# A change to a kernel

A Trainium2 kernel in Tile for eight cores. Each change is traced through the code before it is run; then its result is given, and at the end why.

## The inputs

From the reference program:

~~~python
kernel_name = 'mk_xattn_ffn_d1_seqx_r8_0e5efb'
~~~

The reference program's inputs, by name, type and shape, before any split over the cores:

~~~text
x: bfloat16 [16, 128, 256]
ctx_2048: bfloat16 [16, 128, 256]
mask_Bx1x2048_fk1: bfloat16 [16, 1, 256]
L0_xattn_Wq: bfloat16 [128, 128]
L0_xattn_bq: bfloat16 [128]
L0_xattn_Wk: bfloat16 [128, 128]
L0_xattn_bk: bfloat16 [128]
L0_xattn_Wv: bfloat16 [128, 128]
L0_xattn_bv: bfloat16 [128]
L0_ffn_w_norm: bfloat16 [256]
L0_ffn_w_gv: bfloat16 [2048, 256]
L0_ffn_w_out: bfloat16 [256, 1024]
~~~

## The kernel

This version passes the check below.

~~~python
import math
import concourse.bass as bass
import concourse.tile as tile
from concourse import mybir
BF = mybir.dt.bfloat16
F16 = mybir.dt.float16
F32 = mybir.dt.float32
ALU = mybir.AluOpType
ACTF = mybir.ActivationFunctionType
AX = mybir.AxisListType
CORES = ("core_a", "core_b", "hbm")
ALL = [list(range(8))]
EPS = 1e-5
MAGIC = 1536.0
ISQ = 1.0 / math.sqrt(8.0)
def input_shard_spec():
    return {
        "x": (CORES, None, None),
        "ctx_2048": (CORES, None, None),
        "mask_Bx1x2048_fk1": (CORES, None, None),
        "L0_ffn_w_gv": (CORES, None),
        "L0_ffn_w_out": (None, CORES),
    }
def kernel(tc, ins, outs):
    nc = tc.nc
    out = outs[0]
    from concourse.masks import make_identity
    with (
        tc.sbuf_pool(name="const", bufs=1) as cp,
        tc.sbuf_pool(name="work", bufs=2) as wp,
        tc.sbuf_pool(name="exps", bufs=6) as ep,
        tc.psum_pool(name="pbig", bufs=2) as pb,
        tc.psum_pool(name="pmm", bufs=4) as pm,
    ):
        x_sb = cp.tile([128, 2, 256], BF, name="x_sb")
        c_sb = cp.tile([128, 2, 256], BF, name="c_sb")
        wq = cp.tile([128, 128], BF, name="wq")
        wk = cp.tile([128, 128], BF, name="wk")
        wv = cp.tile([128, 128], BF, name="wv")
        bq = cp.tile([128, 1], BF, name="bq")
        bk = cp.tile([128, 1], BF, name="bk")
        bv = cp.tile([128, 128], BF, name="bv")
        ms = cp.tile([128, 2, 2], BF, name="ms")
        wn = cp.tile([128, 256], BF, name="wn")
        wgv = cp.tile([128, 2, 256], BF, name="wgv")
        wo = cp.tile([128, 2, 128], BF, name="wo")
        nc.sync.dma_start(out=x_sb[:], in_=ins["x"][:, :, :].rearrange("b c t -> c b t"))
        nc.scalar.dma_start(out=c_sb[:], in_=ins["ctx_2048"][:, :, :].rearrange("b c t -> c b t"))
        nc.sync.dma_start(out=wk[:], in_=ins["L0_xattn_Wk"][:, :])
        nc.scalar.dma_start(out=wq[:], in_=ins["L0_xattn_Wq"][:, :])
        nc.sync.dma_start(out=wv[:], in_=ins["L0_xattn_Wv"][:, :])
        nc.sync.dma_start(out=bq[:], in_=ins["L0_xattn_bq"][:].rearrange("(p o) -> p o", o=1))
        nc.sync.dma_start(out=bk[:], in_=ins["L0_xattn_bk"][:].rearrange("(p o) -> p o", o=1))
        nc.sync.dma_start(out=ms[:], in_=ins["mask_Bx1x2048_fk1"][:, 0, :].rearrange("b (k p) -> p b k", p=128))
        nc.gpsimd.dma_start(out=wgv[:], in_=ins["L0_ffn_w_gv"][:, :].rearrange("(k p) d -> p k d", p=128))
        nc.gpsimd.dma_start(out=wo[:], in_=ins["L0_ffn_w_out"][:, :].rearrange("(k p) h -> p k h", p=128))
        nc.sync.dma_start(out=bv[:], in_=ins["L0_xattn_bv"][:].partition_broadcast(128))
        nc.sync.dma_start(out=wn[:], in_=ins["L0_ffn_w_norm"][:].partition_broadcast(128))
        ident = cp.tile([128, 128], BF, name="ident")
        make_identity(nc, ident[:])
        ident16 = cp.tile([128, 128], F16, name="ident16")
        nc.vector.tensor_copy(ident16[:], ident[:])
        ones = cp.tile([128, 128], F32, name="ones")
        nc.vector.memset(ones[:], 1.0)
        mjf = cp.tile([128, 4], F32, name="mjf")
        nc.vector.reduce_sum(
            mjf[:], ident[:].rearrange("p (g j d) -> p j g d", g=4, j=4), axis=AX.XY
        )
        pw = cp.tile([128, 4], F32, name="pw")
        nc.vector.memset(pw[:], -0.5)
        nc.vector.memset(pw[:, 1:2], 0.5)
        wT = cp.tile([128, 3, 128], BF, name="wT")
        pt = pm.tile([128, 3, 128], BF, name="pt", tag="mm")
        for i, w in enumerate((wk, wq, wv)):
            nc.tensor.transpose(pt[:, i, :], w[:], ident[:])
        nc.scalar.copy(wT[:], pt[:])
        wkT, wqT, wvT = wT[:, 0, :], wT[:, 1, :], wT[:, 2, :]
        st = cp.tile([128, 2, 6], F32, name="st")
        mv = cp.tile([128, 2, 2], F32, name="mv")
        for b in range(2):
            nc.vector.bn_stats(st[:, b, :], x_sb[:, b, :])
            nc.vector.bn_aggr(mv[:, b, :], st[:, b, :])
        vps = cp.tile([128, 2], F32, name="vps")
        nc.vector.tensor_scalar(vps[:], mv[:, :, 1], EPS, None, ALU.add)
        rst = cp.tile([128, 2], F32, name="rst")
        nc.gpsimd.tensor_tensor(rst[:], vps[:], pw[:, 2:4], ALU.pow)
        xn = cp.tile([128, 2, 256], F16, name="xn")
        for b in range(2):
            nc.vector.tensor_scalar(xn[:, b, :], x_sb[:, b, :], mv[:, b, 0:1], rst[:, b : b + 1], ALU.subtract, ALU.mult)
        k_sb = cp.tile([128, 2, 256], F16, name="k_sb")
        q_sb = cp.tile([128, 2, 256], F16, name="q_sb")
        qm = cp.tile([128, 2, 4, 256], F16, name="qm")
        v_sb = cp.tile([128, 2, 2, 16, 9], F16, name="v_sb")
        pk = pm.tile([128, 2, 256], F32, name="pk", tag="mm")
        nc.tensor.matmul(pk[:], wkT, c_sb[:], start=True, stop=True)
        bk32 = cp.tile([128, 1], F32, name="bk32")
        nc.gpsimd.tensor_copy(bk32[:], bk[:])
        nc.scalar.activation(k_sb[:], pk[:], ACTF.Identity, bias=bk32[:], scale=1.0)
        pv = pm.tile([128, 2, 2, 128], F32, name="pv", tag="mm")
        for b in range(2):
            for k in range(2):
                nc.tensor.matmul(pv[:, b, k, :], c_sb[:, b, k * 128 : k * 128 + 128], wvT, start=True, stop=True)
        vt = cp.tile([128, 2, 2, 128], F32, name="vt")
        for b in range(2):
            nc.vector.tensor_tensor(vt[:, b], pv[:, b], bv[:].unsqueeze(1).broadcast_to([128, 2, 128]), ALU.add)
        ms32 = cp.tile([128, 2, 2], F32, name="ms32")
        nc.gpsimd.tensor_copy(ms32[:], ms[:])
        for b in range(2):
            for k in range(2):
                nc.vector.tensor_scalar(
                    v_sb[:, b, k, :, 0:8], vt[:, b, k, :].rearrange("p (h d) -> p h d", h=16),
                    ms32[:, b, k : k + 1], None, ALU.mult)
        nc.gpsimd.tensor_copy(v_sb[:, :, :, :, 8], ms32[:].unsqueeze(3).broadcast_to([128, 2, 2, 16]))
        pq = pm.tile([128, 2, 256], F32, name="pq", tag="mm")
        nc.tensor.matmul(pq[:], wqT, xn[:], start=True, stop=True)
        for b in range(2):
            nc.vector.tensor_scalar(q_sb[:, b, :], pq[:, b, :], bq[:], None, ALU.add)
            for j in range(4):
                nc.vector.tensor_scalar(qm[:, b, j, :], q_sb[:, b, :], mjf[:, j : j + 1], None, ALU.mult)
        wsum = cp.tile([128, 2], F32, name="wsum")
        nc.vector.tensor_reduce(wsum[:, 0:1], wgv[:].rearrange("p a b -> p (a b)"), axis=AX.X, op=ALU.add, apply_absolute_value=True)
        nc.vector.tensor_reduce(wsum[:, 1:2], wo[:].rearrange("p a b -> p (a b)"), axis=AX.X, op=ALU.add, apply_absolute_value=True)
        wsall = cp.tile([128, 8, 2], F32, name="wsall")
        with tc.collective(replica_groups=ALL, shared_outs=[wsall[:]], sems=1) as cc:
            (recv,) = cc.sems
            n = cc.remote_dma_broadcast_einops(wsall[:], wsum[:], remote_sem=recv, repeat="R p f -> S p R f")
            cc.wait_inc(recv, n, acquire=[wsall[:]])
        pw6 = pm.tile([128, 6, 128], BF, name="pw6", tag="mm")
        for d in range(2):
            for k in range(2):
                nc.tensor.transpose(pw6[:, 2 * d + k, :], wgv[:, k, d * 128 : d * 128 + 128], ident[:])
        for k in range(2):
            nc.tensor.transpose(pw6[:, 4 + k, :], wo[:, k, :], ident[:])
        wraw = cp.tile([128, 768], BF, name="wraw")
        nc.vector.tensor_copy(wraw[:], pw6[:].rearrange("p a b -> p (a b)"))
        psum_ws = pm.tile([128, 16], F32, name="psum_ws", tag="mm")
        nc.tensor.matmul(psum_ws[:], ones[:], wsall[:].rearrange("p r f -> p (r f)"), start=True, stop=True)
        tot = cp.tile([128, 2], F32, name="tot")
        nc.vector.reduce_sum(tot[:], psum_ws[:].rearrange("p (r f) -> p f r", f=2), axis=AX.X)
        mw = cp.tile([128, 2], F32, name="mw")
        nc.vector.tensor_scalar(mw[:, 0:1], tot[:, 0:1], 1.0 / (2048 * 256), EPS, ALU.mult, ALU.max)
        nc.vector.tensor_scalar(mw[:, 1:2], tot[:, 1:2], 1.0 / (1024 * 256), EPS, ALU.mult, ALU.max)
        thr = cp.tile([128, 2], F32, name="thr")
        nthr = cp.tile([128, 2], F32, name="nthr")
        nc.vector.tensor_scalar(thr[:], mw[:], 0.5, None, ALU.mult)
        nc.vector.tensor_scalar(nthr[:], mw[:], -0.5, None, ALU.mult)
        wneg = cp.tile([128, 768], BF, name="wneg")
        wqt = cp.tile([128, 768], BF, name="wqt")
        for i, (lo, hi) in enumerate(((0, 512), (512, 768))):
            nc.vector.tensor_scalar(wneg[:, lo:hi], wraw[:, lo:hi], nthr[:, i : i + 1], -1.0, ALU.is_lt, ALU.mult)
            nc.vector.scalar_tensor_tensor(wqt[:, lo:hi], wraw[:, lo:hi], thr[:, i : i + 1], wneg[:, lo:hi], ALU.is_gt, ALU.add)
        wall = cp.tile([128, 8, 768], BF, name="wall")
        with tc.collective(replica_groups=ALL, shared_outs=[wall[:]], sems=1) as cc:
            (recv,) = cc.sems
            n = cc.remote_dma_broadcast_einops(wall[:], wqt[:], remote_sem=recv, repeat="R p f -> S p R f")
            cc.wait_inc(recv, n, acquire=[wall[:]])
        o_all = [cp.tile([128, 8, 256], BF, name=f"o_all{b}") for b in range(2)]
        def attention(b):
            po = pm.tile([128, 2, 16, 9], F32, name="po", tag="mm")
            for jp in range(2):
                for gp in range(2):
                    es = []
                    for k in range(2):
                        ps = pb.tile([128, 2, 2, 256], F32, name="ps", tag="big")
                        for gi in range(2):
                            r = 32 * (2 * gp + gi)
                            nc.tensor.matmul(
                                ps[:, gi], k_sb[r : r + 32, b, k * 128 : k * 128 + 128],
                                qm[r : r + 32, b, 2 * jp : 2 * jp + 2, :], start=True, stop=True,
                                tile_position=(r, 0))
                        e = ep.tile([128, 2, 2, 256], BF, name="e", tag="e")
                        nc.scalar.activation(e[:], ps[:], ACTF.Exp, scale=ISQ)
                        es.append(e)
                    for gi in range(2):
                        for ji in range(2):
                            h = 4 * (2 * gp + gi) + 2 * jp + ji
                            for t in range(2):
                                for k in range(2):
                                    nc.tensor.matmul(
                                        po[:, t, h, :], es[k][:, gi, ji, t * 128 : t * 128 + 128],
                                        v_sb[:, b, k, h, :], start=(k == 0), stop=(k == 1))
            den = wp.tile([128, 2, 16], F32, name="den")
            nc.vector.tensor_scalar(den[:], po[:, :, :, 8], 1e-30, None, ALU.max)
            rden = wp.tile([128, 2, 16], F32, name="rden")
            nc.vector.reciprocal(rden[:], den[:])
            at = wp.tile([128, 2, 128], F16, name="at")
            for t in range(2):
                nc.vector.scalar_tensor_tensor(
                    at[:, t, :].rearrange("p (h d) -> p h d", h=16), po[:, t, :, 0:8], ms32[:, b, t : t + 1],
                    rden[:, t, :].unsqueeze(2).broadcast_to([128, 16, 8]), ALU.mult, ALU.mult)
            pa = pm.tile([128, 2, 128], F16, name="pa", tag="mm")
            for t in range(2):
                nc.tensor.transpose(pa[:, t, :], at[:, t, :], ident16[:])
            x1 = wp.tile([128, 256], F32, name="x1")
            nc.vector.tensor_tensor(x1[:], pa[:].rearrange("p a b -> p (a b)"), x_sb[:, b, :], ALU.add)
            return x1
        def ffn(b, x1):
            st2 = wp.tile([128, 6], F32, name="st2")
            mv2 = wp.tile([128, 2], F32, name="mv2")
            nc.vector.bn_stats(st2[:], x1[:])
            nc.vector.bn_aggr(mv2[:], st2[:])
            xw = wp.tile([128, 256], F32, name="xw")
            nc.vector.scalar_tensor_tensor(xw[:], x1[:], mv2[:, 0:1], wn[:], ALU.subtract, ALU.mult)
            z = wp.tile([128, 3], F32, name="z")
            nc.vector.tensor_scalar(z[:, 0:2], mv2[:, 1:2].broadcast_to([128, 2]), 1.0 + EPS, EPS * EPS, ALU.mult, ALU.add)
            nc.vector.tensor_scalar(z[:, 2:3], mv2[:, 1:2], EPS, None, ALU.add)
            p3 = wp.tile([128, 3], F32, name="p3")
            nc.gpsimd.tensor_tensor(p3[:], z[:], pw[:, 0:3], ALU.pow)
            mx = wp.tile([128, 1], F32, name="mx")
            nc.vector.tensor_reduce(mx[:], xw[:], axis=AX.X, op=ALU.max, apply_absolute_value=True)
            fl = wp.tile([128, 1], F32, name="fl")
            nc.gpsimd.tensor_scalar(fl[:], p3[:, 1:2], EPS, None, ALU.mult)
            mh = wp.tile([128, 1], F32, name="mh")
            nc.vector.tensor_scalar(mh[:], mx[:], fl[:], 1.0 / 127.0, ALU.max, ALU.mult)
            ch = wp.tile([128, 1], F32, name="ch")
            nc.vector.reciprocal(ch[:], mh[:])
            q16 = wp.tile([128, 2, 128], F16, name="q16")
            nc.vector.tensor_scalar(q16[:].rearrange("p a b -> p (a b)"), xw[:], ch[:], MAGIC, ALU.mult, ALU.add)
            pqt = pm.tile([128, 2, 128], F16, name="pqt", tag="mm")
            for d in range(2):
                nc.tensor.transpose(pqt[:, d, :], q16[:, d, :], ident16[:])
            qT = wp.tile([128, 2, 128], BF, name="qT")
            nc.vector.tensor_scalar(qT[:], pqt[:], MAGIC, None, ALU.subtract)
            a = wp.tile([128, 1], F32, name="a")
            nc.vector.tensor_scalar(a[:], mh[:], p3[:, 0:1], mw[:, 0:1], ALU.mult, ALU.mult)
            ah = wp.tile([128, 1], F32, name="ah")
            nc.vector.tensor_scalar(ah[:], a[:], 0.5, None, ALU.mult)
            ha2 = wp.tile([128, 1], F32, name="ha2")
            nc.vector.tensor_scalar(ha2[:], a[:], ah[:], None, ALU.mult)
            rha2 = wp.tile([128, 1], F32, name="rha2")
            nc.vector.reciprocal(rha2[:], ha2[:])
            fu = wp.tile([128, 1], F32, name="fu")
            nc.vector.tensor_scalar(fu[:], rha2[:], EPS, None, ALU.mult)
            hm = wp.tile([128, 1], F32, name="hm")
            nc.vector.tensor_scalar(hm[:], ha2[:], mw[:, 1:2], None, ALU.mult)
            r1 = wp.tile([128, 1], F32, name="r1")
            nc.gpsimd.tensor_scalar(r1[:], p3[:, 2:3], 1.0, None, ALU.add)
            nm = wp.tile([128, 1], F32, name="nm")
            nc.gpsimd.tensor_tensor(nm[:], mv2[:, 0:1], p3[:, 2:3], ALU.mult)
            base = wp.tile([128, 256], F32, name="base")
            nc.gpsimd.tensor_scalar(base[:], x1[:], r1[:], nm[:], ALU.mult, ALU.subtract)
            u = wp.tile([128, 2, 512], F32, name="u")
            for n in range(2):
                pg = pm.tile([128, 512], F32, name="pg", tag="mm")
                pvv = pm.tile([128, 512], F32, name="pvv", tag="mm")
                for dst, r0 in ((pg, 4 + 2 * n), (pvv, 2 * n)):
                    for d in range(2):
                        nc.tensor.matmul(
                            dst[:].rearrange("p (r o) -> p r o", r=2), qT[:, d, :],
                            wall[:, r0 : r0 + 2, d * 256 : d * 256 + 256], start=(d == 0), stop=(d == 1))
                th = wp.tile([128, 512], F32, name="th")
                nc.scalar.activation(th[:], pg[:], ACTF.Tanh, scale=ah[:])
                t2 = wp.tile([128, 512], F32, name="t2")
                nc.vector.scalar_tensor_tensor(t2[:], th[:], 1.0, pg[:], ALU.add, ALU.mult)
                nc.vector.tensor_tensor(u[:, n, :], t2[:], pvv[:], ALU.mult)
            mu = wp.tile([128, 1], F32, name="mu")
            nc.vector.tensor_reduce(mu[:], u[:].rearrange("p a b -> p (a b)"), axis=AX.X, op=ALU.max, apply_absolute_value=True)
            muc = wp.tile([128, 1], F32, name="muc")
            nc.vector.tensor_scalar(muc[:], mu[:], fu[:], 1.0 / 127.0, ALU.max, ALU.mult)
            cu = wp.tile([128, 1], F32, name="cu")
            nc.vector.reciprocal(cu[:], muc[:])
            u16 = wp.tile([128, 8, 128], F16, name="u16")
            nc.vector.tensor_scalar(u16[:].rearrange("p a b -> p (a b)"), u[:].rearrange("p a b -> p (a b)"), cu[:], MAGIC, ALU.mult, ALU.add)
            sf = wp.tile([128, 1], F32, name="sf")
            nc.vector.tensor_scalar(sf[:], muc[:], hm[:], None, ALU.mult)
            uT = wp.tile([128, 8, 128], BF, name="uT")
            put = pm.tile([128, 8, 128], F16, name="put", tag="mm")
            for n in range(8):
                nc.tensor.transpose(put[:, n, :], u16[:, n, :], ident16[:])
            nc.vector.tensor_scalar(uT[:], put[:], MAGIC, None, ALU.subtract)
            pf = pm.tile([128, 256], F32, name="pf", tag="mm")
            for n in range(8):
                nc.tensor.matmul(pf[:], uT[:, n, :], wall[:, n, 512:768], start=(n == 0), stop=(n == 7))
            ob = wp.tile([128, 256], BF, name="ob")
            nc.vector.scalar_tensor_tensor(ob[:], pf[:], sf[:], base[:], ALU.mult, ALU.add)
            oa = o_all[b]
            with tc.collective(replica_groups=ALL, shared_outs=[oa[:]], sems=1) as cc:
                (recv,) = cc.sems
                n = cc.remote_dma_broadcast_einops(oa[:], ob[:], remote_sem=recv, repeat="R p f -> S p R f")
                cc.wait_inc(recv, n, acquire=[oa[:]])
            nc.sync.dma_start(out=out[:, :, :].rearrange("(r b) c t -> b c r t", b=2)[b], in_=oa[:])
        x1a = attention(0)
        x1b = attention(1)
        ffn(0, x1a)
        ffn(1, x1b)
~~~

## The check

Each version is built for the chip and then run in the instruction-level simulator with its race detector on. The run must end, and the outputs must be finite and agree with the reference within bounds. A version can fail by a data race, a semaphore race, a deadlock, NaN or inf, wrong values, a read of memory that it has not written, or a refusal by the build. The simulator fills memory that was never written with NaN and refuses most reads of bytes that still belong to an earlier tile. Tile gives a tile its slot at its first write; tiles of one tag take their slots in the order in which the code first writes them, while other ready work may be reordered; a deadlock over slots is found when the kernel is built.

## Change 1, to the kernel above

~~~diff
--- before.py
+++ after.py
@@ -2,6 +2,7 @@
 import concourse.bass as bass
 import concourse.tile as tile
 from concourse import mybir
+from concourse.masks import make_identity
 BF = mybir.dt.bfloat16
 F16 = mybir.dt.float16
 F32 = mybir.dt.float32
@@ -24,7 +25,6 @@
 def kernel(tc, ins, outs):
     nc = tc.nc
     out = outs[0]
-    from concourse.masks import make_identity
     with (
         tc.sbuf_pool(name="const", bufs=1) as cp,
         tc.sbuf_pool(name="work", bufs=2) as wp,
@@ -40,121 +40,141 @@
         bq = cp.tile([128, 1], BF, name="bq")
         bk = cp.tile([128, 1], BF, name="bk")
         bv = cp.tile([128, 128], BF, name="bv")
-        ms = cp.tile([128, 2, 2], BF, name="ms")
+        ms = cp.tile([128, 4], BF, name="ms")
         wn = cp.tile([128, 256], BF, name="wn")
         wgv = cp.tile([128, 2, 256], BF, name="wgv")
         wo = cp.tile([128, 2, 128], BF, name="wo")
         nc.sync.dma_start(out=x_sb[:], in_=ins["x"][:, :, :].rearrange("b c t -> c b t"))
-        nc.scalar.dma_start(out=c_sb[:], in_=ins["ctx_2048"][:, :, :].rearrange("b c t -> c b t"))
-        nc.sync.dma_start(out=wk[:], in_=ins["L0_xattn_Wk"][:, :])
         nc.scalar.dma_start(out=wq[:], in_=ins["L0_xattn_Wq"][:, :])
-        nc.sync.dma_start(out=wv[:], in_=ins["L0_xattn_Wv"][:, :])
+        nc.sync.dma_start(out=c_sb[:], in_=ins["ctx_2048"][:, :, :].rearrange("b c t -> c b t"))
+        nc.scalar.dma_start(out=wk[:], in_=ins["L0_xattn_Wk"][:, :])
         nc.sync.dma_start(out=bq[:], in_=ins["L0_xattn_bq"][:].rearrange("(p o) -> p o", o=1))
         nc.sync.dma_start(out=bk[:], in_=ins["L0_xattn_bk"][:].rearrange("(p o) -> p o", o=1))
-        nc.sync.dma_start(out=ms[:], in_=ins["mask_Bx1x2048_fk1"][:, 0, :].rearrange("b (k p) -> p b k", p=128))
-        nc.gpsimd.dma_start(out=wgv[:], in_=ins["L0_ffn_w_gv"][:, :].rearrange("(k p) d -> p k d", p=128))
-        nc.gpsimd.dma_start(out=wo[:], in_=ins["L0_ffn_w_out"][:, :].rearrange("(k p) h -> p k h", p=128))
+        nc.sync.dma_start(out=wv[:], in_=ins["L0_xattn_Wv"][:, :])
         nc.sync.dma_start(out=bv[:], in_=ins["L0_xattn_bv"][:].partition_broadcast(128))
-        nc.sync.dma_start(out=wn[:], in_=ins["L0_ffn_w_norm"][:].partition_broadcast(128))
+        nc.sync.dma_start(out=ms[:], in_=ins["mask_Bx1x2048_fk1"][:, 0, :].rearrange("b (k p) -> p (b k)", p=128))
         ident = cp.tile([128, 128], BF, name="ident")
         make_identity(nc, ident[:])
-        ident16 = cp.tile([128, 128], F16, name="ident16")
-        nc.vector.tensor_copy(ident16[:], ident[:])
-        ones = cp.tile([128, 128], F32, name="ones")
-        nc.vector.memset(ones[:], 1.0)
-        mjf = cp.tile([128, 4], F32, name="mjf")
-        nc.vector.reduce_sum(
-            mjf[:], ident[:].rearrange("p (g j d) -> p j g d", g=4, j=4), axis=AX.XY
-        )
+        nc.gpsimd.dma_start(out=wgv[:], in_=ins["L0_ffn_w_gv"][:, :].rearrange("(k p) d -> p k d", p=128))
         pw = cp.tile([128, 4], F32, name="pw")
         nc.vector.memset(pw[:], -0.5)
         nc.vector.memset(pw[:, 1:2], 0.5)
-        wT = cp.tile([128, 3, 128], BF, name="wT")
-        pt = pm.tile([128, 3, 128], BF, name="pt", tag="mm")
-        for i, w in enumerate((wk, wq, wv)):
-            nc.tensor.transpose(pt[:, i, :], w[:], ident[:])
-        nc.scalar.copy(wT[:], pt[:])
-        wkT, wqT, wvT = wT[:, 0, :], wT[:, 1, :], wT[:, 2, :]
+        ones = cp.tile([128, 128], F32, name="ones")
+        nc.vector.memset(ones[:], 1.0)
+        onb = cp.tile([128, 128], BF, name="onb")
+        nc.vector.memset(onb[:], 1.0 / 128.0)
+        ident16 = cp.tile([128, 128], F16, name="ident16")
+        nc.vector.tensor_copy(ident16[:], ident[:])
+        mjf = cp.tile([128, 4], F32, name="mjf")
+        nc.vector.reduce_sum(mjf[:], ident[:].rearrange("p (g j d) -> p j g d", g=4, j=4), axis=AX.XY)
         st = cp.tile([128, 2, 6], F32, name="st")
         mv = cp.tile([128, 2, 2], F32, name="mv")
+        vps = cp.tile([128, 2], F32, name="vps")
+        rst = cp.tile([128, 2], F32, name="rst")
+        xn = cp.tile([128, 2, 256], F16, name="xn")
         for b in range(2):
             nc.vector.bn_stats(st[:, b, :], x_sb[:, b, :])
             nc.vector.bn_aggr(mv[:, b, :], st[:, b, :])
-        vps = cp.tile([128, 2], F32, name="vps")
-        nc.vector.tensor_scalar(vps[:], mv[:, :, 1], EPS, None, ALU.add)
-        rst = cp.tile([128, 2], F32, name="rst")
-        nc.gpsimd.tensor_tensor(rst[:], vps[:], pw[:, 2:4], ALU.pow)
-        xn = cp.tile([128, 2, 256], F16, name="xn")
-        for b in range(2):
-            nc.vector.tensor_scalar(xn[:, b, :], x_sb[:, b, :], mv[:, b, 0:1], rst[:, b : b + 1], ALU.subtract, ALU.mult)
+            nc.vector.tensor_scalar(vps[:, b : b + 1], mv[:, b, 1:2], EPS, None, ALU.add)
+            nc.gpsimd.tensor_tensor(rst[:, b : b + 1], vps[:, b : b + 1], pw[:, 0:1], ALU.pow)
+        wqT = cp.tile([128, 128], BF, name="wqT")
+        wkT = cp.tile([128, 128], BF, name="wkT")
+        wvT = cp.tile([128, 128], BF, name="wvT")
+        for w, wt in ((wq, wqT), (wk, wkT), (wv, wvT)):
+            pt = pm.tile([128, 128], BF, name="pt", tag="mm")
+            nc.tensor.transpose(pt[:], w[:], ident[:])
+            nc.scalar.copy(wt[:], pt[:])
         k_sb = cp.tile([128, 2, 256], F16, name="k_sb")
-        q_sb = cp.tile([128, 2, 256], F16, name="q_sb")
         qm = cp.tile([128, 2, 4, 256], F16, name="qm")
-        v_sb = cp.tile([128, 2, 2, 16, 9], F16, name="v_sb")
-        pk = pm.tile([128, 2, 256], F32, name="pk", tag="mm")
-        nc.tensor.matmul(pk[:], wkT, c_sb[:], start=True, stop=True)
+        v_sb = cp.tile([128, 4, 16, 9], F16, name="v_sb")
+        bq32 = cp.tile([128, 1], F32, name="bq32")
+        bqj = cp.tile([128, 4], F32, name="bqj")
         bk32 = cp.tile([128, 1], F32, name="bk32")
         nc.gpsimd.tensor_copy(bk32[:], bk[:])
-        nc.scalar.activation(k_sb[:], pk[:], ACTF.Identity, bias=bk32[:], scale=1.0)
-        pv = pm.tile([128, 2, 2, 128], F32, name="pv", tag="mm")
-        for b in range(2):
+        nc.gpsimd.tensor_copy(bq32[:], bq[:])
+        nc.gpsimd.tensor_tensor(bqj[:], mjf[:], bq32[:].broadcast_to([128, 4]), ALU.mult)
+        def kq(b):
+            pk = pm.tile([128, 256], F32, name="pk", tag="mm")
+            nc.tensor.matmul(pk[:], wkT[:], c_sb[:, b, :], start=True, stop=True)
+            nc.scalar.activation(k_sb[:, b, :], pk[:], ACTF.Identity, bias=bk32[:], scale=1.0)
+            nc.vector.tensor_scalar(xn[:, b, :], x_sb[:, b, :], mv[:, b, 0:1], rst[:, b : b + 1], ALU.subtract, ALU.mult)
+            pq = pm.tile([128, 256], F32, name="pq", tag="mm")
+            nc.tensor.matmul(pq[:], wqT[:], xn[:, b, :], start=True, stop=True)
+            for j in range(4):
+                if j % 2 == 1 and b == 0:
+                    nc.scalar.activation(qm[:, b, j, :], pq[:], ACTF.Identity, bias=bqj[:, j : j + 1], scale=mjf[:, j : j + 1])
+                else:
+                    nc.vector.tensor_scalar(qm[:, b, j, :], pq[:], bq32[:], mjf[:, j : j + 1], ALU.add, ALU.mult)
+        kq(0)
+        ms32 = cp.tile([128, 4], F32, name="ms32")
+        am = cp.tile([128, 2], F32, name="am")
+        dm = cp.tile([128, 4, 128], F16, name="dm")
+        def vprep():
+            pv = pm.tile([128, 4, 128], F32, name="pv", tag="mm")
+            for i in range(4):
+                nc.tensor.matmul(pv[:, i, :], c_sb[:, i // 2, (i % 2) * 128 : (i % 2) * 128 + 128], wvT[:], start=True, stop=False)
+                nc.tensor.matmul(pv[:, i, :], onb[:], bv[:], start=False, stop=True)
+            nc.gpsimd.tensor_copy(ms32[:], ms[:])
+            nc.vector.tensor_tensor(
+                v_sb[:, :, :, 0:8], pv[:].rearrange("p i (h d) -> p i h d", h=16),
+                ms32[:].unsqueeze(2).unsqueeze(3).broadcast_to([128, 4, 16, 8]), ALU.mult)
+            pms = pm.tile([128, 4], F32, name="pms", tag="mm")
+            nc.tensor.matmul(pms[:], ones[:], ms32[:], start=True, stop=True)
+            sm = cp.tile([128, 2], F32, name="sm")
+            nc.vector.reduce_sum(sm[:], pms[:].rearrange("p (b k) -> p b k", b=2), axis=AX.X)
+            nc.vector.tensor_scalar(am[:], sm[:], 0.0, None, ALU.is_le)
+            msd = cp.tile([128, 4], F32, name="msd")
+            nc.vector.tensor_tensor(
+                msd[:].rearrange("p (b k) -> p b k", b=2), ms32[:].rearrange("p (b k) -> p b k", b=2),
+                am[:].unsqueeze(2).broadcast_to([128, 2, 2]), ALU.add)
+            nc.vector.tensor_copy(v_sb[:, :, :, 8], msd[:].unsqueeze(2).broadcast_to([128, 4, 16]))
+            for i in range(4):
+                nc.vector.tensor_scalar(dm[:, i, :], ident16[:], ms32[:, i : i + 1], None, ALU.mult)
+        wall = cp.tile([128, 8, 768], BF, name="wall")
+        mw = cp.tile([128, 2], F32, name="mw")
+        wnf = cp.tile([128, 256], F32, name="wnf")
+        wraw = cp.tile([128, 768], BF, name="wraw")
+        wsum = cp.tile([128, 2], F32, name="wsum")
+        wsall = cp.tile([128, 8, 2], F32, name="wsall")
+        def wprep1():
+            nc.gpsimd.dma_start(out=wo[:], in_=ins["L0_ffn_w_out"][:, :].rearrange("(k p) h -> p k h", p=128))
+            nc.gpsimd.dma_start(out=wn[:], in_=ins["L0_ffn_w_norm"][:].partition_broadcast(128))
+            nc.vector.tensor_reduce(wsum[:, 0:1], wgv[:].rearrange("p a b -> p (a b)"), axis=AX.X, op=ALU.add, apply_absolute_value=True)
+            nc.vector.tensor_reduce(wsum[:, 1:2], wo[:].rearrange("p a b -> p (a b)"), axis=AX.X, op=ALU.add, apply_absolute_value=True)
+            with tc.collective(replica_groups=ALL, shared_outs=[wsall[:]], sems=1) as cc:
+                (recv,) = cc.sems
+                n = cc.remote_dma_broadcast_einops(wsall[:], wsum[:], remote_sem=recv, repeat="R p f -> S p R f")
+                cc.wait_inc(recv, n, acquire=[wsall[:]])
+            pw6 = pm.tile([128, 6, 128], BF, name="pw6", tag="mm")
+            for d in range(2):
+                for k in range(2):
+                    nc.tensor.transpose(pw6[:, 2 * d + k, :], wgv[:, k, d * 128 : d * 128 + 128], ident[:])
             for k in range(2):
-                nc.tensor.matmul(pv[:, b, k, :], c_sb[:, b, k * 128 : k * 128 + 128], wvT, start=True, stop=True)
-        vt = cp.tile([128, 2, 2, 128], F32, name="vt")
-        for b in range(2):
-            nc.vector.tensor_tensor(vt[:, b], pv[:, b], bv[:].unsqueeze(1).broadcast_to([128, 2, 128]), ALU.add)
-        ms32 = cp.tile([128, 2, 2], F32, name="ms32")
-        nc.gpsimd.tensor_copy(ms32[:], ms[:])
-        for b in range(2):
-            for k in range(2):
-                nc.vector.tensor_scalar(
-                    v_sb[:, b, k, :, 0:8], vt[:, b, k, :].rearrange("p (h d) -> p h d", h=16),
-                    ms32[:, b, k : k + 1], None, ALU.mult)
-        nc.gpsimd.tensor_copy(v_sb[:, :, :, :, 8], ms32[:].unsqueeze(3).broadcast_to([128, 2, 2, 16]))
-        pq = pm.tile([128, 2, 256], F32, name="pq", tag="mm")
-        nc.tensor.matmul(pq[:], wqT, xn[:], start=True, stop=True)
-        for b in range(2):
-            nc.vector.tensor_scalar(q_sb[:, b, :], pq[:, b, :], bq[:], None, ALU.add)
-            for j in range(4):
-                nc.vector.tensor_scalar(qm[:, b, j, :], q_sb[:, b, :], mjf[:, j : j + 1], None, ALU.mult)
-        wsum = cp.tile([128, 2], F32, name="wsum")
-        nc.vector.tensor_reduce(wsum[:, 0:1], wgv[:].rearrange("p a b -> p (a b)"), axis=AX.X, op=ALU.add, apply_absolute_value=True)
-        nc.vector.tensor_reduce(wsum[:, 1:2], wo[:].rearrange("p a b -> p (a b)"), axis=AX.X, op=ALU.add, apply_absolute_value=True)
-        wsall = cp.tile([128, 8, 2], F32, name="wsall")
-        with tc.collective(replica_groups=ALL, shared_outs=[wsall[:]], sems=1) as cc:
-            (recv,) = cc.sems
-            n = cc.remote_dma_broadcast_einops(wsall[:], wsum[:], remote_sem=recv, repeat="R p f -> S p R f")
-            cc.wait_inc(recv, n, acquire=[wsall[:]])
-        pw6 = pm.tile([128, 6, 128], BF, name="pw6", tag="mm")
-        for d in range(2):
-            for k in range(2):
-                nc.tensor.transpose(pw6[:, 2 * d + k, :], wgv[:, k, d * 128 : d * 128 + 128], ident[:])
-        for k in range(2):
-            nc.tensor.transpose(pw6[:, 4 + k, :], wo[:, k, :], ident[:])
-        wraw = cp.tile([128, 768], BF, name="wraw")
-        nc.vector.tensor_copy(wraw[:], pw6[:].rearrange("p a b -> p (a b)"))
-        psum_ws = pm.tile([128, 16], F32, name="psum_ws", tag="mm")
-        nc.tensor.matmul(psum_ws[:], ones[:], wsall[:].rearrange("p r f -> p (r f)"), start=True, stop=True)
-        tot = cp.tile([128, 2], F32, name="tot")
-        nc.vector.reduce_sum(tot[:], psum_ws[:].rearrange("p (r f) -> p f r", f=2), axis=AX.X)
-        mw = cp.tile([128, 2], F32, name="mw")
-        nc.vector.tensor_scalar(mw[:, 0:1], tot[:, 0:1], 1.0 / (2048 * 256), EPS, ALU.mult, ALU.max)
-        nc.vector.tensor_scalar(mw[:, 1:2], tot[:, 1:2], 1.0 / (1024 * 256), EPS, ALU.mult, ALU.max)
-        thr = cp.tile([128, 2], F32, name="thr")
-        nthr = cp.tile([128, 2], F32, name="nthr")
-        nc.vector.tensor_scalar(thr[:], mw[:], 0.5, None, ALU.mult)
-        nc.vector.tensor_scalar(nthr[:], mw[:], -0.5, None, ALU.mult)
-        wneg = cp.tile([128, 768], BF, name="wneg")
-        wqt = cp.tile([128, 768], BF, name="wqt")
-        for i, (lo, hi) in enumerate(((0, 512), (512, 768))):
-            nc.vector.tensor_scalar(wneg[:, lo:hi], wraw[:, lo:hi], nthr[:, i : i + 1], -1.0, ALU.is_lt, ALU.mult)
-            nc.vector.scalar_tensor_tensor(wqt[:, lo:hi], wraw[:, lo:hi], thr[:, i : i + 1], wneg[:, lo:hi], ALU.is_gt, ALU.add)
-        wall = cp.tile([128, 8, 768], BF, name="wall")
-        with tc.collective(replica_groups=ALL, shared_outs=[wall[:]], sems=1) as cc:
-            (recv,) = cc.sems
-            n = cc.remote_dma_broadcast_einops(wall[:], wqt[:], remote_sem=recv, repeat="R p f -> S p R f")
-            cc.wait_inc(recv, n, acquire=[wall[:]])
+                nc.tensor.transpose(pw6[:, 4 + k, :], wo[:, k, :], ident[:])
+            nc.vector.tensor_copy(wraw[:], pw6[:].rearrange("p a b -> p (a b)"))
+            nc.vector.tensor_scalar(wnf[:], wn[:], 1.0 / EPS, None, ALU.mult)
+        def wprep2():
+            pws = pm.tile([128, 16], F32, name="pws", tag="mm")
+            nc.tensor.matmul(pws[:], ones[:], wsall[:].rearrange("p r f -> p (r f)"), start=True, stop=True)
+            tot = cp.tile([128, 2], F32, name="tot")
+            nc.vector.reduce_sum(tot[:], pws[:].rearrange("p (r f) -> p f r", f=2), axis=AX.X)
+            nc.vector.tensor_scalar(mw[:, 0:1], tot[:, 0:1], 1.0 / (2048 * 256), EPS, ALU.mult, ALU.max)
+            nc.vector.tensor_scalar(mw[:, 1:2], tot[:, 1:2], 1.0 / (1024 * 256), EPS, ALU.mult, ALU.max)
+            thr = cp.tile([128, 2], F32, name="thr")
+            nthr = cp.tile([128, 2], F32, name="nthr")
+            nc.vector.tensor_scalar(nthr[:], mw[:], -0.5, None, ALU.mult)
+            nc.vector.tensor_scalar(thr[:], mw[:], 0.5, None, ALU.mult)
+            wneg = cp.tile([128, 768], BF, name="wneg")
+            wqt = cp.tile([128, 768], BF, name="wqt")
+            for i, (lo, hi) in enumerate(((0, 512), (512, 768))):
+                nc.vector.tensor_scalar(wneg[:, lo:hi], wraw[:, lo:hi], nthr[:, i : i + 1], -1.0, ALU.is_lt, ALU.mult)
+                nc.vector.scalar_tensor_tensor(wqt[:, lo:hi], wraw[:, lo:hi], thr[:, i : i + 1], wneg[:, lo:hi], ALU.is_gt, ALU.add)
+            with tc.collective(replica_groups=ALL, shared_outs=[wall[:]], sems=1) as cc:
+                (recv,) = cc.sems
+                n = cc.remote_dma_broadcast_einops(wall[:], wqt[:], remote_sem=recv, repeat="R p f -> S p R f")
+                cc.wait_inc(recv, n, acquire=[wall[:]])
         o_all = [cp.tile([128, 8, 256], BF, name=f"o_all{b}") for b in range(2)]
+        x1s = {}
         def attention(b):
             po = pm.tile([128, 2, 16, 9], F32, name="po", tag="mm")
             for jp in range(2):
@@ -178,40 +198,37 @@
                                 for k in range(2):
                                     nc.tensor.matmul(
                                         po[:, t, h, :], es[k][:, gi, ji, t * 128 : t * 128 + 128],
-                                        v_sb[:, b, k, h, :], start=(k == 0), stop=(k == 1))
-            den = wp.tile([128, 2, 16], F32, name="den")
-            nc.vector.tensor_scalar(den[:], po[:, :, :, 8], 1e-30, None, ALU.max)
+                                        v_sb[:, 2 * b + k, h, :], start=(k == 0), stop=(k == 1))
+                    yield
             rden = wp.tile([128, 2, 16], F32, name="rden")
-            nc.vector.reciprocal(rden[:], den[:])
+            nc.vector.reciprocal(rden[:], po[:, :, :, 8])
             at = wp.tile([128, 2, 128], F16, name="at")
+            nc.vector.tensor_tensor(
+                at[:].rearrange("p t (h d) -> p t h d", h=16), po[:, :, :, 0:8],
+                rden[:].unsqueeze(3).broadcast_to([128, 2, 16, 8]), ALU.mult)
+            px = pm.tile([128, 256], F32, name="px", tag="mm")
+            nc.tensor.matmul(px[:], ident[:], x_sb[:, b, :], start=True, stop=False)
             for t in range(2):
-                nc.vector.scalar_tensor_tensor(
-                    at[:, t, :].rearrange("p (h d) -> p h d", h=16), po[:, t, :, 0:8], ms32[:, b, t : t + 1],
-                    rden[:, t, :].unsqueeze(2).broadcast_to([128, 16, 8]), ALU.mult, ALU.mult)
-            pa = pm.tile([128, 2, 128], F16, name="pa", tag="mm")
-            for t in range(2):
-                nc.tensor.transpose(pa[:, t, :], at[:, t, :], ident16[:])
-            x1 = wp.tile([128, 256], F32, name="x1")
-            nc.vector.tensor_tensor(x1[:], pa[:].rearrange("p a b -> p (a b)"), x_sb[:, b, :], ALU.add)
-            return x1
-        def ffn(b, x1):
+                nc.tensor.matmul(px[:, t * 128 : t * 128 + 128], at[:, t, :], dm[:, 2 * b + t, :], start=False, stop=(t == 1))
+            x1s[b] = px
+            yield
+        def ffn(b, tail):
+            px = x1s[b]
             st2 = wp.tile([128, 6], F32, name="st2")
             mv2 = wp.tile([128, 2], F32, name="mv2")
-            nc.vector.bn_stats(st2[:], x1[:])
+            nc.vector.bn_stats(st2[:], px[:])
             nc.vector.bn_aggr(mv2[:], st2[:])
+            z = wp.tile([128, 2], F32, name="z")
+            nc.vector.tensor_scalar(z[:, 0:1], mv2[:, 1:2], 1.0 + EPS, EPS * EPS, ALU.mult, ALU.add)
+            si = wp.tile([128, 1], F32, name="si")
+            nc.gpsimd.tensor_tensor(si[:], z[:, 0:1], pw[:, 1:2], ALU.pow)
             xw = wp.tile([128, 256], F32, name="xw")
-            nc.vector.scalar_tensor_tensor(xw[:], x1[:], mv2[:, 0:1], wn[:], ALU.subtract, ALU.mult)
-            z = wp.tile([128, 3], F32, name="z")
-            nc.vector.tensor_scalar(z[:, 0:2], mv2[:, 1:2].broadcast_to([128, 2]), 1.0 + EPS, EPS * EPS, ALU.mult, ALU.add)
-            nc.vector.tensor_scalar(z[:, 2:3], mv2[:, 1:2], EPS, None, ALU.add)
-            p3 = wp.tile([128, 3], F32, name="p3")
-            nc.gpsimd.tensor_tensor(p3[:], z[:], pw[:, 0:3], ALU.pow)
+            nc.vector.scalar_tensor_tensor(xw[:], px[:], mv2[:, 0:1], wnf[:], ALU.subtract, ALU.mult)
             mx = wp.tile([128, 1], F32, name="mx")
             nc.vector.tensor_reduce(mx[:], xw[:], axis=AX.X, op=ALU.max, apply_absolute_value=True)
-            fl = wp.tile([128, 1], F32, name="fl")
-            nc.gpsimd.tensor_scalar(fl[:], p3[:, 1:2], EPS, None, ALU.mult)
+            yield
             mh = wp.tile([128, 1], F32, name="mh")
-            nc.vector.tensor_scalar(mh[:], mx[:], fl[:], 1.0 / 127.0, ALU.max, ALU.mult)
+            nc.vector.tensor_scalar(mh[:], mx[:], si[:], 1.0 / 127.0, ALU.max, ALU.mult)
             ch = wp.tile([128, 1], F32, name="ch")
             nc.vector.reciprocal(ch[:], mh[:])
             q16 = wp.tile([128, 2, 128], F16, name="q16")
@@ -221,53 +238,93 @@
                 nc.tensor.transpose(pqt[:, d, :], q16[:, d, :], ident16[:])
             qT = wp.tile([128, 2, 128], BF, name="qT")
             nc.vector.tensor_scalar(qT[:], pqt[:], MAGIC, None, ALU.subtract)
+            nc.vector.tensor_scalar(z[:, 1:2], mv2[:, 1:2], EPS, None, ALU.add)
+            p3 = wp.tile([128, 2], F32, name="p3")
+            nc.gpsimd.tensor_tensor(p3[:], z[:], pw[:, 2:4], ALU.pow)
+            sw = wp.tile([128, 1], F32, name="sw")
+            nc.vector.tensor_scalar(sw[:], p3[:, 0:1], mw[:, 0:1], EPS, ALU.mult, ALU.mult)
             a = wp.tile([128, 1], F32, name="a")
-            nc.vector.tensor_scalar(a[:], mh[:], p3[:, 0:1], mw[:, 0:1], ALU.mult, ALU.mult)
+            nc.vector.tensor_scalar(a[:], mh[:], sw[:], None, ALU.mult)
             ah = wp.tile([128, 1], F32, name="ah")
             nc.vector.tensor_scalar(ah[:], a[:], 0.5, None, ALU.mult)
-            ha2 = wp.tile([128, 1], F32, name="ha2")
-            nc.vector.tensor_scalar(ha2[:], a[:], ah[:], None, ALU.mult)
-            rha2 = wp.tile([128, 1], F32, name="rha2")
-            nc.vector.reciprocal(rha2[:], ha2[:])
+            yield
+            fs = wp.tile([128, 1], F32, name="fs")
+            if tail:
+                nc.vector.tensor_scalar(fs[:], a[:], 1.0, None, ALU.mult)
+            else:
+                nc.vector.tensor_scalar(fs[:], a[:], ah[:], None, ALU.mult)
+            rfs = wp.tile([128, 1], F32, name="rfs")
+            nc.vector.reciprocal(rfs[:], fs[:])
             fu = wp.tile([128, 1], F32, name="fu")
-            nc.vector.tensor_scalar(fu[:], rha2[:], EPS, None, ALU.mult)
+            nc.vector.tensor_scalar(fu[:], rfs[:], EPS, None, ALU.mult)
             hm = wp.tile([128, 1], F32, name="hm")
-            nc.vector.tensor_scalar(hm[:], ha2[:], mw[:, 1:2], None, ALU.mult)
+            nc.vector.tensor_scalar(hm[:], fs[:], mw[:, 1:2], None, ALU.mult)
             r1 = wp.tile([128, 1], F32, name="r1")
-            nc.gpsimd.tensor_scalar(r1[:], p3[:, 2:3], 1.0, None, ALU.add)
+            nc.vector.tensor_scalar(r1[:], p3[:, 1:2], 1.0, None, ALU.add)
             nm = wp.tile([128, 1], F32, name="nm")
-            nc.gpsimd.tensor_tensor(nm[:], mv2[:, 0:1], p3[:, 2:3], ALU.mult)
+            nc.vector.scalar_tensor_tensor(nm[:], mv2[:, 0:1], -1.0, p3[:, 1:2], ALU.mult, ALU.mult)
             base = wp.tile([128, 256], F32, name="base")
-            nc.gpsimd.tensor_scalar(base[:], x1[:], r1[:], nm[:], ALU.mult, ALU.subtract)
+            if tail:
+                nc.scalar.activation(base[:], px[:], ACTF.Identity, bias=nm[:], scale=r1[:])
+            else:
+                nc.vector.tensor_scalar(base[:], px[:], r1[:], nm[:], ALU.mult, ALU.add)
+            yield
             u = wp.tile([128, 2, 512], F32, name="u")
+            mu2 = wp.tile([128, 2], F32, name="mu2")
             for n in range(2):
-                pg = pm.tile([128, 512], F32, name="pg", tag="mm")
-                pvv = pm.tile([128, 512], F32, name="pvv", tag="mm")
+                if tail:
+                    pgv = pb.tile([128, 2, 512], F32, name="pgv", tag="big")
+                    pg, pvv = pgv[:, 0, :], pgv[:, 1, :]
+                else:
+                    pg = pm.tile([128, 512], F32, name="pg", tag="mm")[:]
+                    pvv = pm.tile([128, 512], F32, name="pvv", tag="mm")[:]
                 for dst, r0 in ((pg, 4 + 2 * n), (pvv, 2 * n)):
                     for d in range(2):
                         nc.tensor.matmul(
-                            dst[:].rearrange("p (r o) -> p r o", r=2), qT[:, d, :],
+                            dst.rearrange("p (r o) -> p r o", r=2), qT[:, d, :],
                             wall[:, r0 : r0 + 2, d * 256 : d * 256 + 256], start=(d == 0), stop=(d == 1))
-                th = wp.tile([128, 512], F32, name="th")
-                nc.scalar.activation(th[:], pg[:], ACTF.Tanh, scale=ah[:])
-                t2 = wp.tile([128, 512], F32, name="t2")
-                nc.vector.scalar_tensor_tensor(t2[:], th[:], 1.0, pg[:], ALU.add, ALU.mult)
-                nc.vector.tensor_tensor(u[:, n, :], t2[:], pvv[:], ALU.mult)
+                if tail:
+                    sg = wp.tile([128, 512], F32, name="sg")
+                    nc.scalar.activation(sg[:], pg, ACTF.Silu, scale=a[:])
+                    nc.vector.tensor_tensor(u[:, n, :], sg[:], pvv, ALU.mult)
+                else:
+                    th = wp.tile([128, 512], F32, name="th")
+                    nc.scalar.activation(th[:], pg, ACTF.Tanh, scale=ah[:])
+                    t2 = wp.tile([128, 512], F32, name="t2")
+                    nc.vector.scalar_tensor_tensor(t2[:], th[:], 1.0, pg, ALU.add, ALU.mult)
+                    nc.vector.tensor_tensor(u[:, n, :], t2[:], pvv, ALU.mult)
+                nc.vector.tensor_reduce(mu2[:, n : n + 1], u[:, n, :], axis=AX.X, op=ALU.max, apply_absolute_value=True)
+                yield
             mu = wp.tile([128, 1], F32, name="mu")
-            nc.vector.tensor_reduce(mu[:], u[:].rearrange("p a b -> p (a b)"), axis=AX.X, op=ALU.max, apply_absolute_value=True)
+            nc.vector.tensor_scalar(mu[:], mu2[:, 0:1], mu2[:, 1:2], fu[:], ALU.max, ALU.max)
             muc = wp.tile([128, 1], F32, name="muc")
-            nc.vector.tensor_scalar(muc[:], mu[:], fu[:], 1.0 / 127.0, ALU.max, ALU.mult)
+            nc.vector.tensor_scalar(muc[:], mu[:], 1.0 / 127.0, None, ALU.mult)
             cu = wp.tile([128, 1], F32, name="cu")
             nc.vector.reciprocal(cu[:], muc[:])
             u16 = wp.tile([128, 8, 128], F16, name="u16")
-            nc.vector.tensor_scalar(u16[:].rearrange("p a b -> p (a b)"), u[:].rearrange("p a b -> p (a b)"), cu[:], MAGIC, ALU.mult, ALU.add)
-            sf = wp.tile([128, 1], F32, name="sf")
-            nc.vector.tensor_scalar(sf[:], muc[:], hm[:], None, ALU.mult)
+            uf = u[:].rearrange("p a b -> p (a b)")
+            u16f = u16[:].rearrange("p a b -> p (a b)")
             uT = wp.tile([128, 8, 128], BF, name="uT")
             put = pm.tile([128, 8, 128], F16, name="put", tag="mm")
+            sf = wp.tile([128, 1], F32, name="sf")
+            if tail:
+                magic = cp.tile([128, 1], F32, name="magic")
+                nc.gpsimd.memset(magic[:], MAGIC)
+                nc.vector.tensor_scalar(u16f[:, 0:512], uf[:, 0:512], cu[:], MAGIC, ALU.mult, ALU.add)
+                nc.scalar.activation(u16f[:, 512:], uf[:, 512:], ACTF.Identity, bias=magic[:], scale=cu[:])
+            else:
+                nc.vector.tensor_scalar(u16f, uf, cu[:], MAGIC, ALU.mult, ALU.add)
+            nc.vector.tensor_scalar(sf[:], muc[:], hm[:], None, ALU.mult)
             for n in range(8):
                 nc.tensor.transpose(put[:, n, :], u16[:, n, :], ident16[:])
-            nc.vector.tensor_scalar(uT[:], put[:], MAGIC, None, ALU.subtract)
+            if tail:
+                nmagic = cp.tile([128, 1], F32, name="nmagic")
+                nc.gpsimd.memset(nmagic[:], -MAGIC)
+                nc.vector.tensor_scalar(uT[:, 0:4], put[:, 0:4], MAGIC, None, ALU.subtract)
+                nc.scalar.activation(uT[:, 4:8], put[:, 4:8], ACTF.Identity, bias=nmagic[:], scale=1.0)
+            else:
+                nc.vector.tensor_scalar(uT[:], put[:], MAGIC, None, ALU.subtract)
+            yield
             pf = pm.tile([128, 256], F32, name="pf", tag="mm")
             for n in range(8):
                 nc.tensor.matmul(pf[:], uT[:, n, :], wall[:, n, 512:768], start=(n == 0), stop=(n == 7))
@@ -279,7 +336,28 @@
                 n = cc.remote_dma_broadcast_einops(oa[:], ob[:], remote_sem=recv, repeat="R p f -> S p R f")
                 cc.wait_inc(recv, n, acquire=[oa[:]])
             nc.sync.dma_start(out=out[:, :, :].rearrange("(r b) c t -> b c r t", b=2)[b], in_=oa[:])
-        x1a = attention(0)
-        x1b = attention(1)
-        ffn(0, x1a)
-        ffn(1, x1b)
+            yield
+        at0 = attention(0)
+        next(at0)
+        vprep()
+        next(at0)
+        kq(1)
+        wprep1()
+        next(at0)
+        next(at0)
+        wprep2()
+        next(at0)
+        at1 = attention(1)
+        f0 = ffn(0, False)
+        next(at1)
+        next(f0), next(f0)
+        next(at1)
+        next(f0), next(f0)
+        next(at1)
+        next(f0), next(f0)
+        next(at1)
+        next(at1)
+        for _ in f0:
+            pass
+        for _ in ffn(1, True):
+            pass
~~~

### Trace

**1. The hunks in order.**
- Imports: `make_identity` moves to module level.
- Loads: queues are reordered; `ms` becomes `[128, 4]`; the `wo` and `wn` loads move into `wprep1`.
- Setup: `onb`, `bq32`, `bqj` and separate `wqT`, `wkT`, `wvT` appear. `kq(b)`, `vprep()`, `wprep1()` and `wprep2()` become functions. `v_sb` becomes `[128, 4, 16, 9]`, and `dm` and `am` are new.
- Attention: it becomes a generator with a `yield` after each `gp` trip. The residual is added in the PSUM tile `px` (tag "mm").
- FFN: it becomes a generator with a `tail` variant. `wnf` carries 1/EPS; Silu and `pgv` (tag "big") serve the tail.
- Driver: `next(at0)`, `vprep()`, `next(at0)`, `kq(1)` and so on.

**2. Loads and masks.** `"b (k p) -> p (b k)"` puts the mask of batch b, block k in column 2b+k. `v_sb[:, 2 * b + k, h, :]`, `dm[:, 2 * b + t, :]` and `c_sb[:, i // 2, ...]` use the same numbering. `wo` is loaded at the top of `wprep1`, before its reduce and its transposes. `wn` is loaded before `wnf`.

**3. Q and K.** `kq(0)` writes `k_sb[:, 0]` and all four `qm[:, 0, j]`: j=1 and 3 on ScalarE as `mjf*pq + bqj`, the others on VectorE as `(pq + bq32)*mjf`. `bqj` is `mjf*bq32`, so both forms agree. `wqT`, `wkT` and `rst` are written earlier in the code. These operands are present before `attention(0)` starts.

**4. V accumulation.** Is the shared bank of `pv` safe under repeated `start=True`? Each slice i opens with start and closes with `start=False` before i+1 begins. Clearing bits then leaves finished data alone, as the Trainium skill's PSUM page says that `first_mm` clears bits and not data. The term `onb.T @ bv` is 128 × bv/128 = bv. The product with `ms32` takes one PSUM input. The values are right, whenever `vprep()` runs.

**5. When does `vprep()` run relative to the first reader of `v_sb`?** The driver reads:

`at0 = attention(0)` / `next(at0)` / `vprep()` / `next(at0)`.

The first `next(at0)` runs the body from its top to the first `yield`. In the diff the `yield` stands after the call `nc.tensor.matmul(po[:, t, h, :], ... v_sb[:, 2 * b + k, h, :], ...)`, at the indentation of the `gp` body. The lines between the two hunks are unchanged: old 161 to 177 is 17 lines, new 181 to 197 is also 17, and the base lists exactly 17 there, from `for gp in range(2):` to `for t in range(2):`. None of them is a `yield`.

**6. First trip by hand, b=0, jp=0, gp=0.**
- k=0 and k=1: two `ps` tiles in "big", two `e` tiles; `es` has length 2.
- gi=0, ji=0: h=0; t=0, k=0: a matmul writes `po[:, 0, 0, :]`, reading `es[0]` and `v_sb[:, 0, 0, :]`. Next, k=1 reads `v_sb[:, 1, 0, :]`.
- The heads in the trip are 0, 1, 4 and 5; each gets four matmuls, 16 in all.
- Then `yield`.

Who writes `v_sb` before this? The tile call only declares it. The only writers are in `vprep()`: `v_sb[:, :, :, 0:8]` by `tensor_tensor` and `v_sb[:, :, :, 8]` by `tensor_copy`. `vprep()` is called after this `yield`. In the base, both writers stood before `attention(0)`.

**7. Could the dependency tracker save it?** Dependencies follow access history in the order in which the code issues instructions. The 16 matmuls see no earlier writer of `v_sb`, so no read-after-write edge to `vprep()` can exist. The later writes instead see earlier readers and must follow them. So the matmuls take bytes that nothing has written, on every schedule. The second `next(at0)` (heads 8, 9, 12, 13) comes after `vprep()` and is sound; so is every trip of `at1`.

**8. The form of the failure.** Unwritten SBUF holds NaN, so heads 0, 1, 4 and 5 of `po` for batch 0 would be NaN, later entering `rden`, `at` and `px`. The illegal read is met before any of that. `v_sb` also has no slot until its first write, which is after this read; whether the builder itself objects to such a read the printed lines do not show. Either form stems from a read of memory never written.

**9. Attention's end.** `px` opens with `start=True` over 256 columns from `ident` and `x_sb`, then adds `at.T @ dm` into each half with `start=False`: the bits are set, so it adds. `dm` is a diagonal of the query mask, which replaces the former `ms32` factor. The denominator adds `am` only where a batch's mask sums to zero, where the numerators are zero too. `dm` is written by `vprep()` before the fifth `next(at0)`.

**10. FFN scaling.** `xw` is larger by 1/EPS, so the floor `EPS*sqrt(z)` becomes `si = sqrt(z)`, and `sw` restores EPS. In the tail, `silu(a*g)*v` needs scale a, matching `fs = a`; the other branch keeps `a*ah`. The sign of `nm` is flipped and it is added. These agree with the base. `mw` and `wall` come from `wprep2()`, before `f0` starts.

**11. Slots of "mm" (4).** While `f0` runs between steps of `at1`, `po` of batch 1 and `px` of batch 0 are held, plus `pqt`. `px` is last read at `base`, before `pg` and `pvv`. At the n loop `po`, `pg` and `pvv` make three, and the next `pg` can follow the release of earlier ones. The last step of `at1` writes its `px` after the n loop; `put` and `pf` come after `po` is done. No circular wait shows. `pgv` is 4 KiB, two banks, like `ps`.

**12. Weighing.** The arithmetic rewrites and the slot order hold. The certain fault is the first `next(at0)`: 16 matmuls read `v_sb[:, 0:2]` before `vprep()` has issued any write to it. Forecast: failure by a read of never-written memory, with a builder refusal or a slot deadlock as less likely appearances of the same fault.

Verdict before the run: it reads memory that it has not written, or goes out of bounds (chance of passing: 4 in 100).

### Result

The version read memory that it had not written, or went out of bounds.

~~~text
concourse.bass_interp.WorkerFailure: Worker process crashed during simulation: 1 (exit code 1), 2 (exit code 1), 3 (exit code 1), 5 (exit code 1), 6 (exit code 1), 7 (exit code 1), 8 (exit code 1)
Worker 1 raised RuntimeError: Attempt to read data for sbuf tensor v_sb_174 (id: 34) accessed memory that's uninitialized
(The other workers' errors are in this exception's `raised`, and on stderr.)
~~~

## Trying a fix

Step 6, with step 7, found this fault. The message's v_sb_174 is the tile `v_sb`, read as uninitialized by the first `next(at0)`, ahead of both writers in `vprep()`. The repair has to issue those writers first; moving `vprep()` up one driver line keeps the interleaving.

~~~diff
--- before.py
+++ after.py
@@ -339,6 +339,6 @@
             yield
         at0 = attention(0)
-        next(at0)
         vprep()
+        next(at0)
         next(at0)
         kq(1)
~~~

Creating the generator runs none of its body, so both writes to `v_sb` now precede all 16 matmuls of the first trip, and Tile orders the reads behind them. `pv` and `pms` take "mm" slots before `po` and are released by VectorE reads that need nothing from attention, so slot pressure falls. The five steps of `at0` stay five. The remaining risk is a fault in the rewritten FFN or tail that the early crash hid; the trace makes that unlikely. Chance of passing: 90 in 100.

The patched version passed the check.

The run confirms that issuing `vprep()` ahead of the first `next(at0)` suffices in the simulator; the patched version was not run on a chip. It cures the fault. It gives up issuing the first trip's score matmuls and `ACTF.Exp` ahead of `vprep()`; the rest of the interleaving stays. The rewritten hunks passed together, so none is proven alone.

## Why change 1 failed

Tile makes a read wait only for writers issued before it. In the original kernel the writers of `v_sb` stood before `attention(0)`, which protected these matmuls. A chip would be harmed: the matmuls would take stale SBUF bytes for V and the denominator, giving wrong heads (not run).

The trace in hindsight. Right, and by the real cause; steps 5 to 7 decided it. Recounted: the 17 unchanged lines, and heads 0, 1, 4 and 5, then 8, 9, 12 and 13, all hold. One sentence of step 11 is false: `put` does not come after `po` is done. The sixth step of `f0`, the second call of the third `next(f0), next(f0)`, writes `put` before the last two `next(at1)`, so `po` of batch 1 is still held; only `pf` comes after it. Step 8 left open whether the builder would object; the result settles that the program was built and the simulator refused the read. The conclusion of step 11, that no circular wait arises, and the arithmetic of steps 9 and 10 fit the patched version, which keeps those lines and passed.

To carry over. When straight-line code becomes generators driven by `next()`, list what each `next()` issues up to its `yield`, and check that every buffer read in that stretch has its writer issued earlier.
